# A change to a kernel

A Trainium2 kernel in raw Bass. Each change is traced through the code before it is run; then its result is given, and at the end why.

## The inputs

From the reference program:

~~~python
kernel_name = 'mk_adaln_ffn_d2_seqx_r2_a3fd0e'
~~~

The reference program's inputs, by name, type and shape:

~~~text
x: float32 [32, 128, 2048]
itok_B_3_7: int32 [32]
itok_B_0_7: int32 [32]
itok_B_2182_4065: int32 [32]
_lenS: int32 [32]
L0_cond_A: float32 [8, 2048, 16]
L0_cond_B: float32 [8, 16, 2048]
L0_ffn_up: float32 [16, 128, 512]
L0_ffn_down: float32 [16, 512, 128]
L0_ffn_perm: int32 [2048]
L1_cond_W_sess: float32 [8, 128, 256]
L1_cond_b_sess: float32 [8, 256]
L1_cond_W2: float32 [256, 128]
L1_cond_b2: float32 [128]
L1_ffn_qweight: int32 [2048, 1536]
L1_ffn_weight_scale: float32 [2048, 1]
L1_ffn_weight_zero_point: float32 [2048, 1]
L1_ffn_bias: float32 [2048]
~~~

## The kernel

This version passes the check below. Parts that the changes do not touch are left out, as marked.

~~~python
from contextlib import ExitStack
import numpy as np
import concourse.bass as bass
from concourse import mybir
# ... lines 5 to 10 stand in the diff
P = 128
B, C, D = 32, 128, 2048
NA, R = 8, 16
H, M = 16, 512
NS, HID = 8, 256
NK = D // P
GB = 4
GT = GB * C
NG = B // GB
HQ = 4
NQ = H // HQ
MT = M // P
KG = 7 * R
NIT = NQ * NG
# ... lines 25 to 30 stand in the diff
    if isinstance(i, int) and not 0 <= i2 < LAST:
        return None
# ... lines 33 to 44 stand in the diff
def build(nc, xT, adown, bdown, up, down, w_sess, b_sess, w2, b2, qw, dense, perm, perm_row,
          adapter, session, chan_len, time_len, ident, expand, rows, out):
    with ExitStack() as top:
        def sem(name):
            return top.enter_context(nc.semaphore(name))
        def sb(ctx, name, shape, dt):
            return ctx.enter_context(nc.sbuf_tensor(name, shape, dt))
# ... lines 52 to 58 stand in the diff
        rows_sb = sb(top, "rows_sb", [P, 2], F32)
        perm_sb = sb(top, "perm_sb", [P, NK], I32)
        shift = sb(top, "shift", [P, NK], I32)
        ysum = sb(top, "ysum", [P, STEPS], F32)
        dense_sb = sb(top, "dense_sb", [P, 3, NK], F32)
        nzero = sb(top, "nzero", [P, NK], F32)
        st01 = ExitStack()
        x_idx = sb(st01, "x_idx", [P, NIT, HQ], I32)
# ... lines 67 to 73 stand in the diff
        w2l = sb(st01, "w2l", [P, 2, P], F32R)
        dwt = sb(st01, "dwt", [P, HQ, 2, MT, P], F32R)
        gw = sb(st01, "gw", [P, HQ, NA, M], BF16)
        bxw = sb(st01, "bxw", [P, 2, GT], BF16)
        xt = sb(st01, "xt", [P, 2, HQ, GT], F32)
        psum = top.enter_context(nc.psum_tensor("psum", [P, 8, 512], F32))
        s_small = sem("small_loaded")
        s_tab = sem("tables_ready")
        s_up = sem("up_loaded")
# ... lines 83 to 105 stand in the diff
        s_ph1 = sem("stage0_done")
        st0 = ExitStack()
        up_sb = sb(st0, "up_sb", [P, 2, M], F32)
# ... lines 109 to 130 stand in the diff
        cl_i = sb(st0, "cl_i", [P, B], I32)
        tl_i = sb(st0, "tl_i", [P, B], I32)
        pr_i = sb(st0, "pr_i", [P, D], I32)
        bs_sb = sb(st0, "bs_sb", [P, 2, NS], F32)
        seq = sb(st0, "seq", [P, NS, B], F32)
        pmod = sb(st0, "pmod", [P, NK], I32)
        st0.close()
        st1 = ExitStack()
        xch_ = sb(st1, "x1c_h", [P, 2, GB, HQ * P], F32R)
# ... lines 140 to 152 stand in the diff
        DN, TX, YP, TY = (psum[:, b, :] for b in range(4, 8))
# ... lines 154 to 163 stand in the diff
        s_gs = sem("gelu_split")
        s_dn = sem("down_product")
        s_x1 = sem("x1_ready")
        s_tx = sem("x1_turned")
# ... lines 168 to 170 left out
        s_gl1 = sem("mixer_gelu")
        s_gh1 = sem("mixer_high")
        s_gs1 = sem("mixer_split")
        s_m2 = sem("y_product")
        s_yb = sem("y_bias_added")
# ... lines 176 to 182 stand in the diff
        yr = sb(st2, "yr", [P, 4, GT], F32)
        yh = sb(st2, "yh", [P, 4, GT], F32R)
        yl = sb(st2, "yl", [P, 4, GT], F32R)
        ones = sb(st2, "ones", [P, P], F32)
# ... lines 187 to 213 left out
        def wait_y_used(eng, g, half, k):
            hh = 2 * g + half
            if k >= 4:
                wait(eng, s_yu, hh * (NK - 1) + k - 3)
            elif not (isinstance(hh, int) and hh == 0):
                if k < 3:
                    eng.wait_ge(s_yu, (hh - 1) * (NK - 1) + k + NK - 3)
# ... lines 221 to 225 left out
        def _(sp):
            for dst, src in ((perm_sb, perm), (ad_i, adapter), (se_i, session), (cl_i, chan_len),
                             (tl_i, time_len), (rows_sb, rows), (ident_sb, ident),
                             (expand_sb, expand), (pr_i, perm_row), (b2_sb, b2)):
                sp.dma_start(dst[:], src[:]).then_inc(s_small, 16)
            sp.dma_start(bs_sb[:].rearrange("p a b -> p (a b)"), b_sess[:]).then_inc(s_small, 16)
            sp.dma_start(dense_sb[:].rearrange("p a b -> p (a b)"), dense[:]).then_inc(s_small, 16)
            sp.dma_start(w2raw[:].rearrange("p a b -> p (a b)"), w2[:]).then_inc(s_small, 16)
# ... lines 234 to 258 stand in the diff
            for q in range(NQ):
                for hq in range(HQ):
                    h = q * HQ + hq
# ... lines 262 to 287 stand in the diff
            def load_half(g, half):
                for k in range(NK):
                    n = k % 4
                    it = g + NG * (k // HQ)
                    it = it if isinstance(it, int) else sp.snap(it)
                    wait(sp, s_ysp, (2 * g + half) * NK + k - 3)
                    sp.dma_start(yr[:, n, :],
                                 y_dram[bass.ds(it, 1), :, k % HQ, :].rearrange("o p t -> (o p) t")).then_inc(s_yld[n], 16)
                    if 6 <= k < 14 and not (isinstance(g, int) and g == 0 and half == 0):
                        load_x1(g, half, k - 6)
            def load_x1(g, half, n):
                row = g * D + (half - 1) * 8 * P + n * P
                row = row if isinstance(row, int) else sp.snap(row)
                if n == 0 and isinstance(g, int):
                    sp.wait_ge(s_qf, NK)
                wait(sp, s_o, (2 * g + half - 1) * 8 + n - 3)
                sp.dma_start(x1r[:, n % 4, :], x1_dram[bass.ds(row, P), :]).then_inc(s_x1l[n % 4], 16)
# ... lines 305 to 311 left out
            for n in range(8):
                sp.wait_ge(s_os[n], 16 * NG * 2)
        @block.gpsimd
        def _(pool):
            pool.wait_ge(s_small, SMALL)
            for k in range(NK):
                nc.gpsimd.indirect_dma_start(
                    arow[:, k, :], None, adown[:],
                    bass.IndirectOffsetOnAxis(ap=perm_sb[:, k:k + 1], axis=0)).then_inc(s_apg, 16)
            pool.wait_ge(s_apg, 16 * NK)
            pool.wait_ge(s_tab, 1)
            def gather_x(it, par, n):
                nc.gpsimd.tensor_copy(sx_idx[:, par, :], x_idx[:, bass.ds(it, 1), :].rearrange("p o h -> p (o h)")).then_inc(s_idx, 1)
                pool.wait_ge(s_idx, n)
                pool.sem_inc(s_seen, 1)
                for hq in range(HQ):
                    nc.gpsimd.indirect_dma_start(
                        xt[:, par, hq, :], None, xT[:],
                        bass.IndirectOffsetOnAxis(ap=sx_idx[:, par, hq:hq + 1], axis=0)).then_inc(s_xld[par], 16)
            def gather_w(it, par, n):
                nc.gpsimd.tensor_copy(sw_idx[:, par, :], w_idx[:, bass.ds(it, 1), :].rearrange("p o h -> p (o h)")).then_inc(s_idx, 1)
                pool.wait_ge(s_idx, n)
                pool.sem_inc(s_seen, 1)
                for b in range(GB):
# ... lines 336 to 372 stand in the diff
            pool.wait_ge(s_ph2, 4)
            for k in range(NK):
                wait(pool, s_qf, k - 1)
                nc.gpsimd.indirect_dma_start(
                    qraw[:, k % 2, :], None, qw[:],
                    bass.IndirectOffsetOnAxis(ap=perm_sb[:, k:k + 1], axis=0)).then_inc(s_q[k % 2], 16)
            with pool.Fori(0, 2 * NG) as hh:
                for n in range(8):
                    row = pool.snap(hh * 8 * P + n * P)
                    pool.wait_ge(s_o, hh * 8 + n + 1)
                    pool.sem_inc(s_seen, 1)
                    pool.dma_start(out[bass.ds(row, P), :], dt_[:, n, :]).then_inc(s_os[n], 16)
# ... lines 385 to 416 stand in the diff
            chosen = [None] * GB
            def hidden(i, k, part):
                u = U[(k + part) % 2]
                for m in range(2):
                    for b in range(GB):
                        col = (2 * part + m) * P
                        g_tile = gw[0:KG, k % HQ, bass.ds(chosen[b], 1), col:col + P].rearrange("p o m -> p (o m)")
# ... lines 424 to 430 stand in the diff
                if now:
                    if k % HQ == 0:
                        for b in range(GB):
                            col = (2 * i + k // HQ) * GB + b
# ... lines 435 to 438 left out
                    wait(pe, s_gl, 2 * s)
                    hidden(i, k, 0)
                if tx:
                    j = UNROLL * tx[0] + tx[1]
                    pe.wait_ge(s_x1, j + 1)
                    wait(pe, s_xl, j)
                    for b in range(GB):
                        mm = nc.tensor.transpose(TX[:, b * C:(b + 1) * C],
                                                 xt[:, tx[1] // HQ, tx[1] % HQ, b * C:(b + 1) * C], ident_sb[:])
                    mm.then_inc(s_tx, 1)
                if now:
# ... lines 450 to 460 stand in the diff
                    for m in range(MT):
                        for w, a in ((0, ah), (1, ah), (0, al)):
                            mm = nc.tensor.matmul(DN, dwt[:, hq, w, m, :], a[:, dn[1] % 2, m // 2, m % 2, :],
                                                  start=(n == 0), stop=(n == 3 * MT - 1))
                            n += 1
                    mm.then_inc(s_dn, 1)
                if ty:
# ... lines 468 to 476 stand in the diff
                    if b == 0:
                        pe.wait_ge(s_wld[par], 16 * GB * (m1[0] + 1))
                        pe.wait_ge(s_xl, v + GB)
                    if now:
                        pe.wait_ge(s_gl, 2 * s + 1)
                    else:
                        pe.wait_ge(s_gl, 2 * STEPS)
                        pe.wait_ge(s_gl1, v - 1)
                    u = U[k % 2]
                    for x in range(2):
                        n = 0
                        for w, a in ((0, xch_), (1, xch_), (0, xcl_)):
                            mm = nc.tensor.matmul(u[:, x, :], ws[:, par, b, w, x * P:(x + 1) * P],
                                                  a[:, par, b, :], start=(n == 0), stop=(n == 2))
                            n += 1
                    mm.then_inc(s_m1, 1)
                if m2:
# ... lines 494 to 503 stand in the diff
            pe.sem_inc(s_m2, CREDIT)
            step_loop(pe, step, 8)
            pe.sem_inc(s_ph2, 1)
            pe.wait_ge(s_ph2, 4)
            for b in range(B):
                pe.wait_ge(s_sd, b + 2)
                bank = b // GB
                mm = nc.tensor.matmul(psum[:, bank, b % GB * C:(b % GB + 1) * C], ones[:], sdiag[:, b % 2, :],
                                      start=True, stop=True)
                mm.then_inc(s_sm, 1)
            def dense_group(g):
                for half in range(2):
                    for k in range(NK):
                        pe.wait_ge(s_qf, k + 1)
                        pe.wait_ge(s_ysp, g * 2 * NK + half * NK + k + 1)
                        for n in range(8):
                            if k == 0:
                                if half == 0 and isinstance(g, int):
                                    pe.wait_ge(s_se, n + 1)
                                else:
                                    pe.wait_ge(s_t, g * NK + half * 8 + n - 7)
# ... lines 525 to 527 left out
                            mm = nc.tensor.matmul(psum[:, n, :], q_sb[:, k, col:col + P], yl[:, k % 4, :],
                                                  start=False, stop=(k == NK - 1))
                            if k == NK - 1:
                                mm.then_inc(s_acc, 1)
                            elif n == 7:
                                mm.then_inc(s_yu, 1)
# ... lines 534 to 537 left out
        def _(act):
            act.wait_ge(s_wsp, 1)
            act.dma_start(ws_dram[0:NS * C, :].rearrange("(s c) h -> c s h", c=C),
                          wsp[:].rearrange("p s x h -> p s (x h)").bitcast(F32)).then_inc(s_wst, 16)
            act.dma_start(ws_dram[NS * C:NS * C + 1, :], zrow[:]).then_inc(s_wst, 16)
            def prepare(g):
# ... lines 544 to 573 stand in the diff
                s = UNROLL * i + k
                wait(act, s_dn, s - 1)
# ... lines 576 to 582 stand in the diff
                if now:
                    act.wait_ge(s_u, 2 * s + 1)
                    gelu(i, k, 0)
                if tx:
                    j = UNROLL * tx[0] + tx[1]
                    act.wait_ge(s_tx, j + 1)
                    if tx[1] % HQ == 0:
                        wait(act, s_m1, j - HQ)
                    dst = xch_[:, tx[1] // HQ, :, tx[1] % HQ * P:(tx[1] % HQ + 1) * P]
                    nc.scalar.activation(dst, TX.rearrange("p (b t) -> p b t", b=GB), ACT.Copy).then_inc(s_xh, 1)
                if now:
                    act.wait_ge(s_u, 2 * s + 2)
                    gelu(i, k, 1)
# ... lines 596 to 603 stand in the diff
                    wait(act, s_gs1, v)
                    b = UNROLL * (m1[0] % (NG // 2)) + m1[1]
                    for x in range(2):
                        a = nc.scalar.activation(raw[:, 2, x, :], U[k % 2][:, x, :], ACT.Gelu,
                                                 bias=bias_v[:, x, bass.ds(b, 1)])
                    a.then_inc(s_gl1, 1)
# ... lines 610 to 627 stand in the diff
                act.wait_ge(s_sm, GB * (bank + 1))
                nc.scalar.activation(sum_sb[:, bank, :], psum[:, bank, :], ACT.Copy).then_inc(s_se, 1)
            def unpack(k):
                act.wait_ge(s_qb, k + 1)
                nc.scalar.activation(q_sb[:, k, :], qraw[:, k % 2, :], ACT.Copy).then_inc(s_qf, 1)
            def y_high(g, half, k):
                act.wait_ge(s_yld[k % 4], 16 * (8 * g + 4 * half + k // 4 + 1))
                wait_y_used(act, g, half, k)
                nc.scalar.activation(yh[:, k % 4, :], yr[:, k % 4, :], ACT.Copy).then_inc(s_yh, 1)
# ... lines 637 to 659 left out
        def _(dve):
# ... lines 661 to 690 left out
            v.tensor_tensor(wsp[:, :, 1, :], wraw[:], wsp[:, :, 0, :].bitcast(F32), ALU.subtract).then_inc(s_wsp, 1)
# ... lines 692 to 701 left out
            v.tensor_copy(seq[:, 0, :], seq[:, 1, :]).then_inc(s_tab, 1)
            dve.wait_ge(s_tab, 1)
            dve.wait_ge(s_apg, 16 * NK)
            base = done
# ... lines 706 to 755 stand in the diff
                    wait(dve, s_ty, v3)
                    b = UNROLL * (ym_item[0] % (NG // 2)) + ym_item[1]
# ... lines 758 to 763 stand in the diff
                    low(k % 2, 0, s_gs)
                if tx:
                    j = UNROLL * tx[0] + tx[1]
                    dve.wait_ge(s_xh, j + 1)
                    cols = slice(tx[1] % HQ * P, (tx[1] % HQ + 1) * P)
                    par = tx[1] // HQ
                    v.tensor_tensor(xcl_[:, par, :, cols], TX.rearrange("p (b t) -> p b t", b=GB),
                                    xch_[:, par, :, cols].bitcast(F32), ALU.subtract).then_inc(s_xl, 1)
# ... lines 772 to 783 stand in the diff
            dve.sem_inc(s_ph2, 1)
            dve.wait_ge(s_ph2, 4)
            v.memset(ones[:], 1.0).then_inc(s_sd, 1)
            n_tot = 0
            ys = ysum[:].rearrange("p (q b) -> p q b", b=B)
            for a, b in ((ys[:, 0, :], ys[:, 1, :]), (ytot[:], ys[:, 2, :]), (ytot[:], ys[:, 3, :])):
                v.tensor_tensor(ytot[:], a, b, ALU.add).then_inc(s_tot, 1)
                n_tot += 1
                dve.wait_ge(s_tot, n_tot)
            for b in range(B):
                wait(dve, s_sm, b - 1)
                v.tensor_scalar(sdiag[:, b % 2, :], ident_sb[:], ytot[:, b:b + 1], None, ALU.mult).then_inc(s_sd, 1)
# ... lines 796 to 799 left out
            def y_low(g, half, k):
                dve.wait_ge(s_yh, (2 * g + half) * NK + k + 1)
                v.tensor_tensor(yl[:, k % 4, :], yr[:, k % 4, :], yh[:, k % 4, :].bitcast(F32),
                                ALU.subtract).then_inc(s_ysp, 1)
            def zero_point(g, half):
                last_g = g - 1 if half == 0 else g
                for n in range(8):
                    nn = 8 * (1 - half) + n
                    dve.wait_ge(s_acc, (2 * g + half - 1) * 8 + n + 1)
                    wait(dve, s_os[n], 16 * (2 * g + half - 1))
# ... lines 810 to 880 left out
~~~

## The check

Each version is built for the chip and then run in the instruction-level simulator with its race detector on. The run must end, and the outputs must be finite and agree with the reference within bounds. A version can fail by a data race, a semaphore race, a deadlock, NaN or inf, wrong values, a read of memory that it has not written, or a refusal by the build. The simulator fills memory that was never written with NaN and refuses most reads of bytes that still belong to an earlier tile. The race detector takes semaphore waits and drains, with what follows from them, as order. Queue order serves between TensorE's matmuls and transposes, except in the row-tile case below; on another engine it does not order a compute instruction's write after an earlier compute instruction's read, whatever the distance. It also counts as data races, when nothing orders them, two engines on one PSUM bank and 32-partition quadrant, reads included; two matmuls from different row tiles of one tiling mode into one bank and quadrant; and two Pool instructions in which different Q7 cores both read or both write the same 16 partitions, the cores being counted from each operand's start partition. A wait on an engine's compute instruction covers its earlier compute instructions. Most reads of SBUF or PSUM bytes last written under another tensor's name are refused, padding included.

## Change 1, to the kernel above

~~~diff
--- before.py
+++ after.py
@@ -5,6 +5,7 @@
 F32 = mybir.dt.float32
 F32R = mybir.dt.float32r
 BF16 = mybir.dt.bfloat16
+F16 = mybir.dt.float16
 I32 = mybir.dt.int32
 ALU = mybir.AluOpType
 ACT = mybir.ActivationFunctionType
@@ -25,6 +26,8 @@
 STEPS = NIT * HQ
 UNROLL = 8
 LAST = STEPS // UNROLL
+AHEAD = 2
+KC = NK // HQ
 CREDIT = 1
 def earlier(i, k, lag):
     i2, k2 = i + (k - lag) // UNROLL, (k - lag) % UNROLL
@@ -33,12 +36,15 @@
     return i2, k2
 def step_loop(engine, body, tail):
     for k in range(UNROLL):
-        body(0, k)
-    with engine.Fori(1, LAST) as i:
+        body(0, k, k // HQ + AHEAD)
+    with engine.Fori(1, (NG - AHEAD) // 2) as i:
         for k in range(UNROLL):
-            body(i, k)
+            body(i, k, 2 * i + (k // HQ + AHEAD))
+    with engine.Fori((NG - AHEAD) // 2, LAST) as i:
+        for k in range(UNROLL):
+            body(i, k, None)
     for k in range(tail):
-        body(LAST, k)
+        body(LAST, k, None)
 def wait(engine, sem, count):
     if not (isinstance(count, int) and count <= 0):
         engine.wait_ge(sem, count)
@@ -52,7 +58,6 @@
         g_dram = nc.dram_tensor("g_parts", [H, 3, R, NA, M], BF16).ap()
         bx_dram = nc.dram_tensor("bx_parts", [NG, P, GT], BF16).ap()
         ws_dram = nc.dram_tensor("ws_parts", [NS * C + 1, 2 * HID], F32).ap()
-        dw_dram = nc.dram_tensor("down_parts", [H, P, 2 * MT * P], F32).ap()
         y_dram = nc.dram_tensor("y_rows", [NIT, P, HQ, GT], F32).ap()
         x1_dram = nc.dram_tensor("x1_rows", [NG * D, GT], F32).ap()
         ident_sb = sb(top, "ident_sb", [P, P], F32)
@@ -67,7 +72,7 @@
         w_idx = sb(st01, "w_idx", [P, NIT, GB], I32)
         ad_v = sb(st01, "ad_v", [P, NIT, GB], I32)
         time_f = sb(st01, "time_f", [P, B], F32)
-        permrow_f = sb(st01, "permrow_f", [P, D], F32)
+        permrow_f = sb(st01, "permrow_f", [P, D], F16)
         bias_v = sb(st01, "bias_v", [P, 2, B], F32)
         b2_sb = sb(st01, "b2_sb", [P, 1], F32)
         w2h = sb(st01, "w2h", [P, 2, P], F32R)
@@ -83,23 +88,24 @@
         s_bld = sem("b_loaded")
         s_apg = sem("a_rows_loaded")
         s_acol = sem("a_tiles_picked")
-        s_xc = [sem(f"x_chunk_loaded{c}") for c in range(4)]
+        s_xc = [sem(f"x_chunk_loaded{c}") for c in range(2)]
         s_xcu = sem("x_chunk_used")
         s_draw = sem("down_loaded")
+        s_dpart = sem("down_part_made")
         s_gmm = sem("g_product")
         s_ghi = sem("g_high")
         s_gsp = sem("g_split")
         s_gst = sem("g_stored")
+        s_bxa = sem("bx_chunk_added")
         s_bxe = sem("bx_copied")
         s_sel = sem("select_ready")
         s_bxs = sem("bx_selected")
         s_bsp = sem("bx_split")
         s_bst = sem("bx_stored")
+        s_bst1 = sem("later_bx_stored")
         s_wsp = sem("w_split")
         s_wst = sem("w_stored")
         s_dhi = sem("down_high")
-        s_dsp = sem("down_split")
-        s_dst = sem("down_stored")
         s_dv = sem("vector_step")
         s_bmid = sem("bx_middle")
         s_tot = sem("y_totals")
@@ -109,22 +115,13 @@
         arow = sb(st0, "arow", [P, NK, P], F32)
         acol = sb(st0, "acol", [P, 2, P], F32)
         zrow = sb(st0, "zrow", [1, 2 * HID], F32)
-        bcol = sb(st0, "bcol", [P, NK, P], F32)
-        xch = sb(st0, "xch", [P, 4, 4, GT], F32)
         gpart = sb(st0, "gpart", [P, 3, 2, M], BF16)
         grest = sb(st0, "grest", [P, 2, M], F32)
-        bx_sb = sb(st0, "bx_sb", [P, GT], F32)
-        bxp = sb(st0, "bxp", [P, 3, GT], BF16)
-        bxrest = sb(st0, "bxrest", [P, GT], F32)
-        sel = sb(st0, "sel", [P, GB, P], F32)
-        expand_sb = sb(st0, "expand_sb", [P, P], F32)
-        amask = sb(st0, "amask", [P, B], F32)
         cmask = sb(st0, "cmask", [P, B], F32)
         w_row = sb(st0, "w_row", [P, 2, B], F32)
         wraw = sb(st0, "wraw", [P, NS, HID], F32)
         wsp = sb(st0, "wsp", [P, NS, 2, HID], F32R)
-        draw = sb(st0, "draw", [P, 2, MT * P], F32)
-        dsp = sb(st0, "dsp", [P, 2, 2, MT * P], F32R)
+        draw0 = sb(st0, "draw0", [P, HQ, MT * P], F32)
         w2raw = sb(st0, "w2raw", [P, 2, P], F32)
         ad_i = sb(st0, "ad_i", [P, B], I32)
         se_i = sb(st0, "se_i", [P, B], I32)
@@ -140,13 +137,27 @@
         xcl_ = sb(st1, "x1c_l", [P, 2, GB, HQ * P], F32R)
         ws = sb(st1, "ws", [P, 2, GB, 2, HID], F32R)
         raw = sb(st1, "act_raw", [P, 3, 2, 512], F32)
-        ah = sb(st1, "act_h", [P, 2, 3, 2, 512], F32R)
-        al = sb(st1, "act_l", [P, 2, 3, 2, 512], F32R)
+        ah = sb(st1, "act_h", [P, 2, 2, 2, 512], F32R)
+        al = sb(st1, "act_l", [P, 2, 2, 2, 512], F32R)
+        mh = sb(st1, "mixer_h", [P, 2, 512], F32R)
+        ml = sb(st1, "mixer_l", [P, 2, 512], F32R)
         yb = sb(st1, "y_biased", [P, 512], F32)
         ym = sb(st1, "y_masked", [P, 512], F32)
-        yt = sb(st1, "y_turned", [P, 2, HQ, P], F32)
+        yt = sb(st1, "y_turned", [P, HQ, P], F32)
         sx_idx = sb(st1, "step_x_idx", [P, 2, HQ], I32)
         sw_idx = sb(st1, "step_w_idx", [P, 2, GB], I32)
+        stb = ExitStack()
+        bcol = sb(stb, "bcol", [P, NK, P], F32)
+        xch = sb(stb, "xch", [P, 2, KC // 2, GT], F32)
+        bx_sb = sb(stb, "bx_sb", [P, GT], F32)
+        bxp = sb(stb, "bxp", [P, 3, GT], BF16)
+        sel = sb(stb, "sel", [P, GB, P], F32)
+        expand_sb = sb(stb, "expand_sb", [P, P], F32)
+        amask = sb(stb, "amask", [P, B], F32)
+        stb.close()
+        stc = ExitStack()
+        draw = sb(stc, "draw", [P, HQ, MT * P], F32)
+        stc.close()
         st1.close()
         st01.close()
         U = [psum[:, 0:2, :], psum[:, 2:4, :]]
@@ -154,10 +165,11 @@
         s_gld = [sem(f"g_loaded{n}") for n in range(HQ)]
         s_bld1 = [sem(f"bx_loaded{n}") for n in range(2)]
         s_wld = [sem(f"w_loaded{n}") for n in range(2)]
-        s_dld = [sem(f"down_parts_loaded{n}") for n in range(HQ)]
+        s_dld = sem("down_parts_ready")
         s_xld = [sem(f"x_rows_loaded{n}") for n in range(2)]
         s_x1st = [sem(f"x1_rows_stored{n}") for n in range(2)]
         s_seen = sem("pool_waited")
+        s_sp_seen = sem("sync_waited")
         s_idx = sem("step_idx_ready")
         s_u = sem("hidden_product")
         s_gl = sem("gelu_done")
@@ -176,7 +188,7 @@
         s_ym = sem("y_mask_applied")
         s_ty = sem("y_turned_product")
         s_ye = sem("y_turned_copied")
-        s_yst = [sem(f"y_stored{n}") for n in range(2)]
+        s_yst = sem("y_stored")
         st2 = ExitStack()
         q_sb = sb(st2, "q_sb", [P, NK, D], F32R)
         sum_sb = sb(st2, "sum_sb", [P, NG, GT], F32)
@@ -234,25 +246,35 @@
             sp.dma_start(wraw[:], w_sess[:].rearrange("(s c) h -> c s h", c=C)).then_inc(s_small, 16)
             sp.dma_start(bcol[:], bdown.rearrange("(k p) r -> p k r", p=P)).then_inc(s_bld, 16)
             def load_chunk(g, c):
-                src = xT[bass.ds(g * D + c * 4 * P, 4 * P), :].rearrange("(k p) t -> p k t", p=P)
-                sp.dma_start(xch[:, c, :, :], src).then_inc(s_xc[c], 16)
-            def load_weights(g):
+                for h in range(2):
+                    row = g * D + (c * KC + h * (KC // 2)) * P
+                    row = row if isinstance(row, int) else sp.snap(row)
+                    wait(sp, s_xcu, 2 * (HQ * g + c) + h - 1)
+                    sp.dma_start(xch[:, h, :, :],
+                                 xT[bass.ds(row, KC // 2 * P), :].rearrange("(k p) t -> p k t", p=P)).then_inc(s_xc[h], 16)
+            def load_up(g):
+                g = g if isinstance(g, int) else sp.snap(g)
+                wait(sp, s_gmm, g)
                 sp.dma_start(up_sb[:].rearrange("p h m -> p (h m)"),
                              up[:, bass.ds(g * 2 * M, 2 * M)]).then_inc(s_up, 16)
-                sp.dma_start(draw[:].rearrange("p a m -> p (a m)"),
-                             down[:, bass.ds(g * 2 * MT * P, 2 * MT * P)]).then_inc(s_draw, 16)
-            load_weights(0)
-            for c in range(4):
+            def load_down(q, dst):
+                sp.dma_start(dst[:].rearrange("p a m -> p (a m)"),
+                             down[:, q * HQ * MT * P:(q + 1) * HQ * MT * P]).then_inc(s_draw, 16)
+            load_up(0)
+            load_chunk(0, 0)
+            load_down(0, draw0)
+            for c in range(1, HQ):
                 load_chunk(0, c)
-            with sp.Fori(1, NG) as g:
-                sp.wait_ge(s_gmm, g)
-                sp.wait_ge(s_dsp, g)
-                load_weights(g)
-                for c in range(4):
-                    sp.wait_ge(s_xcu, 4 * g - 3 + c)
-                    load_chunk(g, c)
-            def load_bx(g, par, free):
+            load_up(1)
+            for c in range(HQ):
+                load_chunk(1, c)
+            with sp.Fori(2, H // 2) as g:
+                load_up(g)
+            def load_bx(g, par, free, stored):
                 g = g if isinstance(g, int) else sp.snap(g)
+                if not (isinstance(stored, int) and stored == 0):
+                    wait(sp, s_bst1, stored)
+                    sp.sem_inc(s_sp_seen, 1)
                 wait(sp, s_u, free)
                 sp.dma_start(bxw[:, par, :],
                              bx_dram[bass.ds(g, 1), :, :].rearrange("o p m -> (o p) m")).then_inc(s_bld1[par], 16)
@@ -262,26 +284,36 @@
                     wait(sp, s_u, 2 * (STEPS // NQ * q - HQ + 1 + hq) if q else 0)
                     if h % 2 == 0:
                         sp.wait_ge(s_gst, 48 * (h // 2 + 1))
-                        sp.wait_ge(s_dst, 16 * (h // 2 + 1))
                     for rep in range(4):
                         parts, lo, n = ((0, 2), 2 * R * rep, 2 * R) if rep < 3 else ((2, 3), 6 * R, R)
                         sp.dma_start(gw[lo:lo + n, hq, :, :].rearrange("p a m -> p (a m)"),
                                      g_dram[h, parts[0]:parts[1], :, :, :].rearrange("x r a m -> (x r) (a m)")).then_inc(s_gld[hq], 16)
-                    wait(sp, s_dn, (STEPS // NQ * q - HQ + 1 + hq) if q else 0)
-                    sp.dma_start(dwt[:, hq, :, :, :].rearrange("p x m d -> p (x m d)").bitcast(F32),
-                                 dw_dram[h, :, :]).then_inc(s_dld[hq], 16)
                 def iteration(j, par):
                     it = NG * q + 2 * j + par
+                    ahead = q == 0 and not (isinstance(j, int) and j == NG // 2 - 1)
+                    if ahead:
+                        for c in range(2):
+                            load_chunk(it + AHEAD, c)
                     if not (isinstance(j, int) and it == NIT - 1):
-                        load_bx((2 * j + par + 1) % NG, 1 - par, 2 * HQ * it)
+                        last = isinstance(j, int) and j == NG // 2 - 1 and par == 1
+                        load_bx((2 * j + par + 1) % NG, 1 - par, 2 * HQ * it, 0 if q or last else 64 * it)
+                    if ahead:
+                        for c in range(2, HQ):
+                            load_chunk(it + AHEAD, c)
                 if q == 0:
-                    sp.wait_ge(s_bst, 64 * NG)
-                    load_bx(0, 0, 0)
+                    sp.wait_ge(s_bst, 64 * AHEAD)
+                    load_bx(0, 0, 0, 0)
                 iteration(0, 0)
                 iteration(0, 1)
                 with sp.Fori(1, NG // 2 - 1) as j:
                     iteration(j, 0)
                     iteration(j, 1)
+                if q + 1 < NQ:
+                    if q == 0:
+                        sp.wait_ge(s_bst1, 64 * (NG - AHEAD))
+                    else:
+                        sp.wait_ge(s_dld, HQ * (q + 1))
+                    load_down(q + 1, draw)
                 iteration(NG // 2 - 1, 0)
                 iteration(NG // 2 - 1, 1)
             sp.wait_ge(s_ph2, 4)
@@ -336,37 +368,56 @@
                     nc.gpsimd.indirect_dma_start(
                         ws[:, par, b, :, :].rearrange("p x h -> p (x h)").bitcast(F32), None, ws_dram[:],
                         bass.IndirectOffsetOnAxis(ap=sw_idx[:, par, b:b + 1], axis=0)).then_inc(s_wld[par], 16)
-            def scatter_x1(it, par):
-                for hq in range(HQ):
-                    pool.wait_ge(s_x1, HQ * it + hq + 1)
-                    pool.sem_inc(s_seen, 1)
-                    nc.gpsimd.indirect_dma_start(
-                        x1_dram[:], bass.IndirectOffsetOnAxis(ap=sx_idx[:, par, hq:hq + 1], axis=0),
-                        xt[:, par, hq, :], None).then_inc(s_x1st[par], 16)
+            def scatter_x1(it, par, hq):
+                pool.wait_ge(s_x1, HQ * it + hq + 1)
+                pool.sem_inc(s_seen, 1)
+                nc.gpsimd.indirect_dma_start(
+                    x1_dram[:], bass.IndirectOffsetOnAxis(ap=sx_idx[:, par, hq:hq + 1], axis=0),
+                    xt[:, par, hq, :], None).then_inc(s_x1st[par], 16)
             pool.sem_inc(s_ph1, 1)
             gather_x(0, 0, 1)
             gather_x(1, 1, 2)
             enter_stage1(pool)
             pool.wait_ge(s_wst, 32)
             gather_w(0, 0, 3)
-            def iteration(it, par, first):
-                scatter_x1(it, par)
+            def down_parts(q, hq):
+                pool.wait_ge(s_draw, 16 * (q + 1))
+                nc.gpsimd.tensor_copy(dwt[:, hq, 0, :, :].rearrange("p m d -> p (m d)"), draw[:, hq, :]).then_inc(s_dpart, 1)
+                pool.wait_ge(s_dpart, (q - 1) * HQ + hq + 1)
+                nc.gpsimd.tensor_tensor(dwt[:, hq, 1, :, :].rearrange("p m d -> p (m d)"), draw[:, hq, :],
+                                        dwt[:, hq, 0, :, :].rearrange("p m d -> p (m d)").bitcast(F32),
+                                        ALU.subtract).then_inc(s_dld, 1)
+            def iteration(it, par, quad):
+                for hq in range(HQ):
+                    scatter_x1(it, par, hq)
+                    if quad is not None and quad + 1 < NQ:
+                        down_parts(quad + 1, hq)
                 if not (isinstance(it, int) and it >= NIT - 2):
                     pool.wait_ge(s_tx, HQ * (it + 1))
-                    pool.wait_ge(s_x1st[par], 16 * HQ * (first + 1))
+                    pool.wait_ge(s_x1st[par], 16 * HQ * ((it - par) // 2 + 1))
                     pool.sem_inc(s_seen, 1)
                     gather_x(it + 2, par, 2 * it + 4)
                 if not (isinstance(it, int) and it == NIT - 1):
                     wait(pool, s_m1, HQ * it)
                     pool.sem_inc(s_seen, 1)
                     gather_w(it + 1, 1 - par, 2 * it + 5 if not (isinstance(it, int) and it >= NIT - 2) else 2 * NIT)
-            iteration(0, 0, 0)
-            iteration(1, 1, 0)
-            with pool.Fori(1, NIT // 2 - 1) as j:
-                iteration(2 * j, 0, j)
-                iteration(2 * j + 1, 1, j)
-            iteration(NIT - 2, 0, 0)
-            iteration(NIT - 1, 1, 0)
+            def store_bx(g):
+                pool.wait_ge(s_bsp, g + 1)
+                pool.sem_inc(s_seen, 1)
+                for lo, part in ((0, 0), (32, 1), (64, 2), (96, 0)):
+                    pool.dma_start(bx_dram[bass.ds(g, 1), lo:lo + 32, :].rearrange("o p t -> (o p) t"),
+                                   bxp[lo:lo + 32, part, :]).then_inc(s_bst1, 16)
+            for q in range(NQ):
+                def pair(j):
+                    for par in range(2):
+                        it = NG * q + 2 * j + par
+                        iteration(it, par, q if isinstance(j, int) and j == NG // 2 - 1 and par == 1 else None)
+                        if q == 0 and not (isinstance(j, int) and j == NG // 2 - 1):
+                            store_bx(it + AHEAD)
+                pair(0)
+                with pool.Fori(1, NG // 2 - 1) as j:
+                    pair(j)
+                pair(NG // 2 - 1)
             for par in range(2):
                 pool.wait_ge(s_x1st[par], 16 * HQ * NIT // 2)
             pool.sem_inc(s_ph2, 1)
@@ -385,32 +436,40 @@
         @block.tensor
         def _(pe):
             pe.wait_ge(s_bld, 16)
-            def adapter_rows(g):
+            def weights(g):
                 pe.wait_ge(s_up, 16 * g + 16)
                 pe.wait_ge(s_acol, g + 1)
                 wait(pe, s_gsp, g)
                 for n in range(2):
                     mm = nc.tensor.matmul(psum[:, n, :], acol[:, n, :], up_sb[:, n, :], start=True, stop=True)
                 mm.then_inc(s_gmm, 1)
-                wait(pe, s_bxe, g)
-                for k in range(NK):
-                    if k % 4 == 0:
-                        pe.wait_ge(s_xc[k // 4], 16 * g + 16)
-                    mm = nc.tensor.matmul(psum[:, 2, :], bcol[:, k, :], xch[:, k // 4, k % 4, :],
-                                          start=(k == 0), stop=(k == NK - 1))
-                    if k % 4 == 3:
+            def bx_chunk(g, c):
+                n = HQ * g + c
+                wait(pe, s_bxa, n)
+                for k in range(KC):
+                    h = k // (KC // 2)
+                    if k % (KC // 2) == 0:
+                        pe.wait_ge(s_xc[h], 16 * (n + 1))
+                    mm = nc.tensor.matmul(TY, bcol[:, c * KC + k, :], xch[:, h, k % (KC // 2), :],
+                                          start=(k == 0), stop=(k == KC - 1))
+                    if k % (KC // 2) == KC // 2 - 1:
                         mm.then_inc(s_xcu, 1)
-                pe.wait_ge(s_bxe, g + 1)
+            def bx_select(g):
+                pe.wait_ge(s_bxa, HQ * (g + 1))
                 pe.wait_ge(s_sel, g + 1)
-                wait(pe, s_bsp, g)
                 for b in range(GB):
-                    mm = nc.tensor.matmul(psum[:, 3, b * C:(b + 1) * C], sel[:, b, :],
+                    mm = nc.tensor.matmul(YP[:, b * C:(b + 1) * C], sel[:, b, :],
                                           bx_sb[:, b * C:(b + 1) * C], start=True, stop=True)
                 mm.then_inc(s_bxs, 1)
-            adapter_rows(0)
-            with pe.Fori(1, NG) as g:
-                adapter_rows(g)
-            pe.wait_ge(s_bsp, NG)
+            for g in range(AHEAD):
+                weights(g)
+                for c in range(HQ):
+                    bx_chunk(g, c)
+                bx_select(g)
+                pe.wait_ge(s_bxe, g + 1)
+            with pe.Fori(AHEAD, H // 2) as g:
+                weights(g)
+            pe.wait_ge(s_gsp, H // 2)
             pe.sem_inc(s_ph1, 1)
             enter_stage1(pe)
             adapters = ad_v[0:1, :, :].rearrange("p i b -> p (i b)")
@@ -424,7 +483,7 @@
                         mm = nc.tensor.matmul(u[:, m, b * C:(b + 1) * C], g_tile,
                                               bxw[0:KG, k // HQ, b * C:(b + 1) * C], start=True, stop=True)
                 mm.then_inc(s_u, 1)
-            def step(i, k):
+            def step(i, k, group):
                 s = UNROLL * i + k
                 now, dn, tx = earlier(i, k, 0), earlier(i, k, 1), earlier(i, k, 2)
                 m1, m2, ty = earlier(i, k, 6), earlier(i, k, 7), earlier(i, k, 8)
@@ -450,11 +509,15 @@
                     if earlier(i, k, 7):
                         pe.wait_ge(s_gl1, s - 6)
                     hidden(i, k, 1)
+                if group is not None:
+                    if ty:
+                        wait(pe, s_ye, UNROLL * ty[0] + ty[1] + CREDIT)
+                    bx_chunk(group, k % HQ)
                 if dn:
                     j = UNROLL * dn[0] + dn[1]
                     par, hq = dn[1] // HQ, dn[1] % HQ
                     if par == 0:
-                        pe.wait_ge(s_dld[hq], 16 * (dn[0] // (NG // 2) + 1))
+                        pe.wait_ge(s_dld, dn[0] // (NG // 2) * HQ + (hq + 1))
                     pe.wait_ge(s_gs, 2 * j + 2)
                     wait(pe, s_x1, j)
                     n = 0
@@ -468,9 +531,15 @@
                     v = UNROLL * ty[0] + ty[1]
                     pe.wait_ge(s_ym, v + 1)
                     wait(pe, s_ye, v + CREDIT)
+                    if group is not None:
+                        pe.wait_ge(s_bxa, HQ * group + k % HQ + 1)
                     for t in range(HQ):
                         mm = nc.tensor.transpose(TY[:, t * P:(t + 1) * P], ym[:, t * P:(t + 1) * P], ident_sb[:])
                     mm.then_inc(s_ty, 1)
+                if group is not None and k % HQ == HQ - 1:
+                    if m2:
+                        wait(pe, s_yb, UNROLL * m2[0] + m2[1])
+                    bx_select(group)
                 if m1:
                     v = UNROLL * m1[0] + m1[1]
                     par, b = m1[1] // GB, m1[1] % GB
@@ -494,10 +563,12 @@
                     v = UNROLL * m2[0] + m2[1]
                     pe.wait_ge(s_gs1, v + 1)
                     wait(pe, s_yb, v)
+                    if group is not None and k % HQ == HQ - 1:
+                        pe.wait_ge(s_bxe, group + 1)
                     n = 0
                     for x in range(2):
-                        for w, a in ((w2h, ah), (w2l, ah), (w2h, al)):
-                            mm = nc.tensor.matmul(YP, w[:, x, :], a[:, m2[1] % 2, 2, x, :],
+                        for w, a in ((w2h, mh), (w2l, mh), (w2h, ml)):
+                            mm = nc.tensor.matmul(YP, w[:, x, :], a[:, x, :],
                                                   start=(n == 0), stop=(n == 5))
                             n += 1
                     mm.then_inc(s_m2, 1)
@@ -544,30 +615,27 @@
                 act.wait_ge(s_gmm, g + 1)
                 wait(act, s_gst, 48 * g)
                 nc.scalar.activation(gpart[:, 0, :, :], psum[:, 0:2, :], ACT.Copy).then_inc(s_ghi, 1)
-                act.wait_ge(s_draw, 16 * g + 16)
-                wait(act, s_dst, 16 * g)
-                nc.scalar.activation(dsp[:, :, 0, :], draw[:], ACT.Copy).then_inc(s_dhi, 1)
                 act.wait_ge(s_gsp, g + 1)
                 for part in range(3):
                     act.dma_start(g_dram[bass.ds(2 * g, 2), part, :, :, :].rearrange("h r a m -> (r a) h m"),
                                   gpart[:, part, :, :]).then_inc(s_gst, 16)
-                act.wait_ge(s_dsp, g + 1)
-                act.dma_start(dw_dram[bass.ds(2 * g, 2), :, :].rearrange("h p x -> p h x"),
-                              dsp[:].rearrange("p h x m -> p h (x m)").bitcast(F32)).then_inc(s_dst, 16)
-                act.wait_ge(s_xcu, 4 * g + 4)
-                wait(act, s_bxs, g)
-                nc.scalar.activation(bx_sb[:], psum[:, 2, :], ACT.Copy).then_inc(s_bxe, 1)
+            def bx_copy(g):
+                act.wait_ge(s_bxs, g + 1)
+                nc.scalar.activation(bx_sb[:], YP, ACT.Copy).then_inc(s_bxe, 1)
+            for g in range(AHEAD):
+                prepare(g)
+                if g == 0:
+                    act.wait_ge(s_draw, 16)
+                    nc.scalar.activation(dwt[:, :, 0, :, :].rearrange("p h m d -> p h (m d)"), draw0[:],
+                                         ACT.Copy).then_inc(s_dhi, 1)
+                bx_copy(g)
                 act.wait_ge(s_bsp, g + 1)
                 for lo, part in ((0, 0), (32, 1), (64, 2), (96, 0)):
-                    act.dma_start(bx_dram[bass.ds(g, 1), lo:lo + 32, :].rearrange("o p t -> (o p) t"),
-                                  bxp[lo:lo + 32, part, :]).then_inc(s_bst, 16)
-            prepare(0)
-            with act.Fori(1, NG) as g:
+                    act.dma_start(bx_dram[g, lo:lo + 32, :], bxp[lo:lo + 32, part, :]).then_inc(s_bst, 16)
+            with act.Fori(AHEAD, H // 2) as g:
                 prepare(g)
             act.wait_ge(s_wst, 32)
-            act.wait_ge(s_gst, 48 * NG)
-            act.wait_ge(s_bst, 64 * NG)
-            act.wait_ge(s_dst, 16 * NG)
+            act.wait_ge(s_gst, 48 * (H // 2))
             act.sem_inc(s_ph1, 1)
             enter_stage1(act)
             def gelu(i, k, part):
@@ -576,7 +644,7 @@
                 nc.scalar.activation(ah[:, k % 2, part, :, :], U[(k + part) % 2], ACT.Gelu)
                 wait(act, s_gs, 2 * s - 1 + part)
                 nc.scalar.activation(raw[:, part, :, :], U[(k + part) % 2], ACT.Gelu).then_inc(s_gl, 1)
-            def step(i, k):
+            def step(i, k, group):
                 s = UNROLL * i + k
                 now, tx = earlier(i, k, 0), earlier(i, k, 2)
                 m1, m2, ty = earlier(i, k, 6), earlier(i, k, 7), earlier(i, k, 8)
@@ -596,8 +664,10 @@
                 if ty:
                     v = UNROLL * ty[0] + ty[1]
                     act.wait_ge(s_ty, v + 1)
-                    wait(act, s_yst[k % 2], 8 * (v - ty[1] % 2) + CREDIT)
-                    nc.scalar.activation(yt[:, k % 2, :, :].rearrange("p a b -> p (a b)"), TY, ACT.Copy).then_inc(s_ye, 1)
+                    wait(act, s_yst, 16 * v + CREDIT)
+                    nc.scalar.activation(yt[:].rearrange("p a b -> p (a b)"), TY, ACT.Copy).then_inc(s_ye, 1)
+                if group is not None and k % HQ == HQ - 1:
+                    bx_copy(group)
                 if m1:
                     v = UNROLL * m1[0] + m1[1]
                     act.wait_ge(s_m1, v + 1)
@@ -610,18 +680,16 @@
                 if ty:
                     act.wait_ge(s_ye, UNROLL * ty[0] + ty[1] + 1 + CREDIT)
                     y_dst = y_dram[bass.ds(2 * ty[0] + ty[1] // GB, 1), :, :, ty[1] % GB * C:(ty[1] % GB + 1) * C]
-                    act.dma_start(y_dst.rearrange("o p k t -> (o p) k t"), yt[:, k % 2, :, :]).then_inc(s_yst[k % 2], 16)
+                    act.dma_start(y_dst.rearrange("o p k t -> (o p) k t"), yt[:]).then_inc(s_yst, 16)
                 if m2:
                     v = UNROLL * m2[0] + m2[1]
                     act.wait_ge(s_m2, v + 1 + CREDIT)
                     wait(act, s_ym, v)
                     nc.scalar.activation(yb[:], YP, ACT.Identity, bias=b2_sb[:, 0:1]).then_inc(s_yb, 1)
             act.sem_inc(s_ye, CREDIT)
-            for n in range(2):
-                act.sem_inc(s_yst[n], CREDIT)
+            act.sem_inc(s_yst, CREDIT)
             step_loop(act, step, 8)
-            for n in range(2):
-                act.wait_ge(s_yst[n], 8 * STEPS + CREDIT)
+            act.wait_ge(s_yst, 16 * STEPS + CREDIT)
             act.sem_inc(s_ph2, 1)
             act.wait_ge(s_ph2, 4)
             for bank in range(NG):
@@ -706,50 +774,64 @@
             def prepare(g):
                 wait(dve, s_gmm, g)
                 v.tensor_copy(acol[:], arow[:, bass.ds(2 * g, 2), :]).then_inc(s_acol, 1)
-                wait(dve, s_bxs, g)
-                for b in range(GB):
-                    a = v.tensor_scalar(sel[:, b, :], expand_sb[:], amask[:, bass.ds(g * GB + b, 1)], None, ALU.mult)
-                a.then_inc(s_sel, 1)
                 dve.wait_ge(s_ghi, g + 1)
                 v.tensor_tensor(grest[:], psum[:, 0:2, :], gpart[:, 0, :, :], ALU.subtract).then_inc(s_dv, 1)
-                dve.wait_ge(s_dv, 4 * g + (base + 1))
+                dve.wait_ge(s_dv, 2 * g + (base + 1))
                 v.tensor_copy(gpart[:, 1, :, :], grest[:]).then_inc(s_dv, 1)
-                dve.wait_ge(s_dv, 4 * g + (base + 2))
+                dve.wait_ge(s_dv, 2 * g + (base + 2))
                 v.tensor_tensor(gpart[:, 2, :, :], grest[:], gpart[:, 1, :, :], ALU.subtract).then_inc(s_gsp, 1)
                 dve.wait_ge(s_gsp, g + 1)
-                dve.wait_ge(s_dhi, g + 1)
-                v.tensor_tensor(dsp[:, :, 1, :], draw[:], dsp[:, :, 0, :].bitcast(F32), ALU.subtract).then_inc(s_dsp, 1)
-                dve.wait_ge(s_bxs, g + 1)
-                wait(dve, s_bst, 64 * g)
-                v.tensor_copy(bxp[:, 0, :], psum[:, 3, :]).then_inc(s_dv, 1)
-                dve.wait_ge(s_dv, 4 * g + (base + 3))
-                v.tensor_tensor(bxrest[:], psum[:, 3, :], bxp[:, 0, :], ALU.subtract).then_inc(s_dv, 1)
-                dve.wait_ge(s_dv, 4 * g + (base + 4))
-                v.tensor_copy(bxp[:, 1, :], bxrest[:]).then_inc(s_bmid, 1)
-                dve.wait_ge(s_bmid, g + 1)
-                v.tensor_tensor(bxp[:, 2, :], bxrest[:], bxp[:, 1, :], ALU.subtract).then_inc(s_bsp, 1)
-                dve.wait_ge(s_bsp, g + 1)
-            prepare(0)
-            with dve.Fori(1, NG) as g:
+            def bx_add(g, c):
+                n = HQ * g + c
+                if c == 0:
+                    wait(dve, s_bxs, g)
+                    for b in range(GB):
+                        a = v.tensor_scalar(sel[:, b, :], expand_sb[:], amask[:, bass.ds(g * GB + b, 1)], None, ALU.mult)
+                    a.then_inc(s_sel, 1)
+                    wait(dve, s_bsp, g)
+                    dve.wait_ge(s_xcu, 2 * n + 2)
+                    v.tensor_copy(bx_sb[:], TY).then_inc(s_bxa, 1)
+                else:
+                    dve.wait_ge(s_bxa, n)
+                    dve.wait_ge(s_xcu, 2 * n + 2)
+                    v.tensor_tensor(bx_sb[:], bx_sb[:], TY, ALU.add).then_inc(s_bxa, 1)
+            def bx_parts(g):
+                dve.wait_ge(s_bxe, g + 1)
+                if isinstance(g, int) and g <= AHEAD:
+                    wait(dve, s_bst, 64 * g)
+                else:
+                    dve.wait_ge(s_bst1, 64 * (g - AHEAD))
+                v.tensor_copy(bxp[:, 0, :], bx_sb[:]).then_inc(s_bmid, 1)
+                dve.wait_ge(s_bmid, 3 * g + 1)
+                v.tensor_tensor(bx_sb[:], bx_sb[:], bxp[:, 0, :], ALU.subtract).then_inc(s_bmid, 1)
+                dve.wait_ge(s_bmid, 3 * g + 2)
+                v.tensor_copy(bxp[:, 1, :], bx_sb[:]).then_inc(s_bmid, 1)
+                dve.wait_ge(s_bmid, 3 * g + 3)
+                v.tensor_tensor(bxp[:, 2, :], bx_sb[:], bxp[:, 1, :], ALU.subtract).then_inc(s_bsp, 1)
+            for g in range(AHEAD):
+                prepare(g)
+                for c in range(HQ):
+                    bx_add(g, c)
+                    if g == 0 and c == 0:
+                        dve.wait_ge(s_dhi, 1)
+                        v.tensor_tensor(dwt[:, :, 1, :, :].rearrange("p h m d -> p h (m d)"), draw0[:],
+                                        dwt[:, :, 0, :, :].rearrange("p h m d -> p h (m d)").bitcast(F32),
+                                        ALU.subtract).then_inc(s_dld, 1)
+                        dve.sem_inc(s_dld, HQ - 1)
+                bx_parts(g)
+            with dve.Fori(AHEAD, H // 2) as g:
                 prepare(g)
             dve.wait_ge(s_wsp, 1)
-            dve.wait_ge(s_dsp, NG)
+            dve.wait_ge(s_dld, HQ)
             dve.sem_inc(s_ph1, 1)
             enter_stage1(dve)
             def low(par, slot, done_sem):
                 v.tensor_tensor(al[:, par, slot, :, :], raw[:, slot, :, :],
                                 ah[:, par, slot, :, :].bitcast(F32), ALU.subtract).then_inc(done_sem, 1)
-            def step(i, k):
+            def step(i, k, group):
                 s = UNROLL * i + k
                 now, dn, tx = earlier(i, k, 0), earlier(i, k, 1), earlier(i, k, 2)
                 m2, ym_item = earlier(i, k, 7), earlier(i, k, 8)
-                if m2:
-                    v2 = UNROLL * m2[0] + m2[1]
-                    dve.wait_ge(s_gl1, v2 + 1)
-                    wait(dve, s_m2, v2 - 1 + CREDIT)
-                    v.tensor_copy(ah[:, m2[1] % 2, 2, :, :], raw[:, 2, :, :]).then_inc(s_gh1, 1)
-                    dve.wait_ge(s_gh1, v2 + 1)
-                    low(m2[1] % 2, 2, s_gs1)
                 if ym_item:
                     v3 = UNROLL * ym_item[0] + ym_item[1]
                     dve.wait_ge(s_yb, v3 + 1)
@@ -758,6 +840,13 @@
                     v.scalar_tensor_tensor(ym[:], permrow_f[:, bass.ds(ym_item[0] // (NG // 2) * HQ * P, HQ * P)],
                                            time_f[:, bass.ds(b, 1)], yb[:], ALU.is_lt, ALU.mult,
                                            accum_out=ysum[:, bass.ds(v3, 1)]).then_inc(s_ym, 1)
+                if m2:
+                    v2 = UNROLL * m2[0] + m2[1]
+                    dve.wait_ge(s_gl1, v2 + 1)
+                    wait(dve, s_m2, v2 + CREDIT)
+                    v.tensor_copy(mh[:], raw[:, 2, :, :]).then_inc(s_gh1, 1)
+                    dve.wait_ge(s_gh1, v2 + 1)
+                    v.tensor_tensor(ml[:], raw[:, 2, :, :], mh[:].bitcast(F32), ALU.subtract).then_inc(s_gs1, 1)
                 if now:
                     dve.wait_ge(s_gl, 2 * s + 1)
                     wait(dve, s_dn, s - 1)
@@ -772,12 +861,16 @@
                 if now:
                     dve.wait_ge(s_gl, 2 * s + 2)
                     low(k % 2, 1, s_gs)
+                if group is not None:
+                    bx_add(group, k % HQ)
                 if dn:
                     j = UNROLL * dn[0] + dn[1]
                     par, hq = dn[1] // HQ, dn[1] % HQ
                     dve.wait_ge(s_dn, j + 1)
                     dve.wait_ge(s_xld[par], 16 * HQ * (dn[0] + 1))
                     v.tensor_tensor(xt[:, par, hq, :], xt[:, par, hq, :], DN, ALU.add).then_inc(s_x1, 1)
+                if group is not None and k % HQ == HQ - 1:
+                    bx_parts(group)
             step_loop(dve, step, 8)
             for watched, count in ((s_x1, STEPS), (s_ym, STEPS), (s_xl, STEPS), (s_gs1, STEPS)):
                 dve.wait_ge(watched, count)
~~~

### Trace

1. The diff, in order.
- Constants and `step_loop`: F16, `AHEAD=2`, `KC=4`; the loop splits into i=0, 1..2, 3..15, tail, with a `group` argument.
- Buffers: `dw_dram` dropped, `permrow_f` F16; `bcol, xch, bx_sb, bxp, sel, expand_sb, amask` move to `stb` above `st1`; `draw` in `stc`; `draw0` in st0; `mh/ml` replace slot 2 of `ah/al`; one `yt`.
- Semaphores: two `s_xc`, new `s_bxa, s_bst1, s_dpart, s_sp_seen`; single `s_dld` and `s_yst`.
- SP: chunk halves, `load_up`, `load_down`, `load_bx` with `stored`.
- Pool: `down_parts`, `store_bx`, quarter loops.
- PE, ACT, DVE: bx for groups 0, 1 in stage 0, for 2..7 inside steps 0..23, on TY (bank 7) and YP (bank 6).

2. Space and overlays, bytes per partition. top: 512+8+64+64+512+192+64=1416. st01: 3*512+128+4096+256+4+2048+16384+32768+2048+16384=75652. st1: 16384*3+12288+16384*2+4096*2+2048*3+64=108608. stb: 8192+8192+2048+3072+2048+512+128=24192. Total 209868, below the usable space (the Trainium skill gives about 208 KiB). Does stb hit live st0? It starts 108608 into the region, so no. `sx_idx`, written before `enter_stage1`, also lies above st0. `draw` is 8192 bytes on `bcol`'s place exactly.

3. Is `draw` loaded over a live `bcol`? SP does `sp.wait_ge(s_bst1, 64 * (NG - AHEAD))` = 384 first. That follows `store_bx(7)`, after `s_bsp` 8, after DVE's last `bx_parts`, after `bx_select(7)` and all chunk matmuls. The DMA fills all of `draw` before Pool's `s_draw` 32. Reloads for q+1=2, 3 wait `s_dld` 8 and 12, when Pool's last subtract on the old part has finished. Closed.

4. `s_dld` in stage 0: DVE's subtract gives 1, `dve.sem_inc(s_dld, HQ - 1)` gives 3, possibly before the subtract ends. Can PE's wait for 1 pass early? `dve.wait_ge(s_dld, HQ)` needs all four before `s_ph1`, and PE steps begin after that barrier. Pool's increments start later still, at 5. The PE count `dn[0] // 4 * HQ + hq + 1` gives 1..4, 5..8, and so on, which matches.

5. Pool writes `dwt[:, hq]` for the next quarter after `s_x1 >= HQ*it+hq+1`, with it=7, 15, 23. DVE's `s_x1` follows `s_dn` of that very step, the last reader of the old `dwt[hq]`. The subtract waits on `s_dpart` 1..12. Both operands are SBUF, legal for Pool. The F32R destination is the dtype that the former copy also wrote.

6. Chunks. Half h of chunk n waits `s_xcu >= 2n+h-1`; the previous use of that half is increment 2(n-1)+h+1, the same number. n=0 skips, n=1 waits 1 and 2, n=31 waits 61 and 62. `s_xc[h]` has one DMA in flight. PE waits `s_bxa` n before overwriting TY; DVE waits `s_xcu` 2n+2 before reading.

7. bx storing counts. `load_bx` at it loads group it+1 with `stored` = 64*it: it=1 needs group 2's 64, it=6 needs 384, it=7 needs nothing new. `bx_parts`: g=2 waits `s_bst` 128; g=3 waits `s_bst1` 64; g=7 waits 320. Each is every earlier store, so bxp is free and partial DMA counts cannot mix.

8. bx_sb hazards. In DVE, c=0 waits `s_bsp` g, later c wait `s_bxa` n. PE reads after `s_bxa`; ACT overwrites after `s_bxs`; DVE splits after `s_bxe`, with `s_bmid` 3g+1..3g+3 between the in-place steps. `sel` is rewritten after `s_bxs` g. Every one has a wait.

9. Bank 7. Before `bx_chunk` in step s, PE waits `s_ye` v+1 with v=s-8, so ACT's previous copy out of TY is done; DVE's read follows through `s_xcu`. The turning of ym then waits `s_bxa >= HQ*group+k%HQ+1`. ACT reads after `s_ty`. DVE and ACT cannot meet there.

10. Bank 6. `bx_select` waits `s_yb` v2, so the earlier YP read is over; the following m2 waits `s_bxe` group+1. At step 3 no m2 exists; the select at step 7 needs `s_bxa` 16, which DVE reaches only after `bx_parts(2)` waited on `s_bxe` 3. Closed.

11. Does one step lock? Take s=11. DVE: ym item 3 (yb from step 10), m2 item 4 (`s_m2` 5, so item 3 from step 10), gelu parts, `bx_add` on PE's chunk, dn, then `bx_parts` on `s_bxe`. PE: hidden, chunk, dn, ty (ym just made, bxa just made), select, m1, m2. ACT: gelus, ty copy, `bx_copy`, m1. Each waits only on something earlier in the step or in a previous one.

12. SP against Pool. In iteration it+1 SP loads chunks 0, 1 of group it+3, then waits for the store of it+2. Pool stores it after `s_tx` 4it+4 and `s_m1` 4it, both made by PE in step 4it+5, which needs chunk 1 only. Chunk 2, first needed at 4it+6, may wait. The 384 wait needs step 25; steps 24..27 use group 6, loaded at it=5. No cycle.

13. Stage 0 order: SP loads up, chunk 0, `draw0`, then chunks 1..3. DVE stops on `s_dhi` after chunk 0; ACT needs only `s_draw` 16 and `s_gsp` 1. `load_up(1)` waits `s_gmm` 1, already made. `s_dv` rises by 2 per group, as waits 2g+1 and 2g+2 expect. Later uses of it, if any, lie in lines left out.

14. Singles. `yt` waits `s_yst >= 16v+1`: with the credit, all v stores. `mh/ml` wait `s_m2` v2+1, all earlier products; raw slot 2 is freed by `s_gs1` after both reads. F16 holds integers to 2048 exactly, and permutation entries stay below that; the line that fills `permrow_f` is left out.

15. Stage 2 does not reach bxp's bytes, and store 7's end reaches Pool through SP's 384 wait and `s_draw`.

16. Weighing: no place stayed open. The riskiest access is the bx accumulation in TY among the y turns, held by the `s_ye` wait before `bx_chunk` and the `s_bxa` wait before the transposes. The remaining doubt is the tight space, with about 2,900 bytes left, and Pool's F32R write. The forecast is a pass.

Verdict before the run: it passes the check (chance of passing: 83 in 100).

### Result

The version passed the check.

## Why change 1 passed

A near version deadlocked:

~~~text
DeadlockException: Deadlock detected!
simulate(): machine quiescent with 22 timeline(s) still parked — deadlock:
  Core 0: PL waits for DVE, DVE waits for PE, PE waits for SP, SP waits for PL.
  The program has branches, so an instruction said to be still to come may never run.
  Core 0: PL is stuck at I-1171 (EventSemaphore, just before kernel.py:365): x1_ready (Sem147) is 3 and must be >= 4. DVE I-10864 (TensorTensor, kernel.py:859) would add 1, but comes 2 instructions after I-10861, where DVE is stuck; 20 more instructions would add to it.
[cut]
~~~

From that version to this one (the hunks that bear on the fault; 6 others are left out):

~~~diff
--- before.py
+++ after.py
@@ -287,12 +291,17 @@
                 def iteration(j, par):
                     it = NG * q + 2 * j + par
+                    ahead = q == 0 and not (isinstance(j, int) and j == NG // 2 - 1)
+                    if ahead:
+                        for c in range(2):
+                            load_chunk(it + AHEAD, c)
                     if not (isinstance(j, int) and it == NIT - 1):
                         last = isinstance(j, int) and j == NG // 2 - 1 and par == 1
-                        load_bx((2 * j + par + 1) % NG, 1 - par, 2 * HQ * it, 0 if q or last else 64 * (it + 2))
-                    if q == 0 and not (isinstance(j, int) and j == NG // 2 - 1):
-                        for c in range(HQ):
+                        load_bx((2 * j + par + 1) % NG, 1 - par, 2 * HQ * it, 0 if q or last else 64 * it)
+                    if ahead:
+                        for c in range(2, HQ):
                             load_chunk(it + AHEAD, c)
                 if q == 0:
-                    load_bx(0, 0, 0, 64)
+                    sp.wait_ge(s_bst, 64 * AHEAD)
+                    load_bx(0, 0, 0, 0)
                 iteration(0, 0)
                 iteration(0, 1)
~~~

The place most likely to break is SP's order in `iteration`: chunk loads against the `load_bx` wait on Pool's store. Pool stores group 2 only after its iteration 0, which needs `s_x1` 4, `s_tx` 4 and the following gathers. DVE makes the fourth `s_x1` in step 4, but `bx_add(3, 0)` stands ahead of that add and needs PE's chunk 0 of group 3.

The near version called `load_bx` first. At it=1 it waited for 64 * (1 + 2) = 192, which includes Pool's store of group 2, and only afterwards loaded any chunk of group 3. That closes the message's ring: PL waits for DVE, DVE for PE, PE for SP, SP for PL, with `x1_ready` at 3 and 4 wanted. The message names PL's wait; that DVE, PE and SP stand at these exact waits is likely, read from the code.

Here `for c in range(2): load_chunk(it + AHEAD, c)` precedes `load_bx`. Pool's store of group 2 needs nothing later than step 5, hence chunks 0 and 1 only; chunks 2 and 3 may follow the wait.

The rule comes from the code: each queue stops at its first unmet wait. The split into `s_bst` and `s_bst1` alone would not open this ring (not run).

The trace in hindsight. The forecast was right. Step 12 decided it: the store after Pool iteration it needs PE step 4it+5, hence chunk 1 of group it+3, and SP loads chunks 0 and 1 before its wait. Recounted for it=0, this gives step 5 and group 3; `s_tx` 4 and `s_m1` 0 agree. Step 11 rightly clears one full step.



Step 14 left open the line that fills `permrow_f`, and step 13 any later use of `s_dv`. Step 2's 209868 recounts correctly, and about 2,900 bytes remain. The pass settles, for the build and simulator, the space, Pool's F32R write and those left-out lines. It settles nothing about the chip.

To carry over. When loads and a wait for another engine's store share one issuing queue, list what that store needs first and check that every such load is issued before the wait.
